# Far-row buffers four deep, first near round folded on the vector engine, one late combine per tile, and in-place mask and output

A Trainium2 kernel in raw Bass, reviewed for correctness before it was run.

## The reference

~~~python
import numpy as np
import jax
import jax.numpy as jnp
def _softmax(x, axis=-1):
    return jax.nn.softmax(x, axis=axis)
def _gelu(x):
    return jax.nn.gelu(x, approximate=True)
def _silu(x):
    return jax.nn.silu(x)
def _sigmoid(x):
    return jax.nn.sigmoid(x)
def _layernorm(x, axis=-1, eps=1e-5):
    m = jnp.mean(x, axis=axis, keepdims=True)
    v = jnp.var(x, axis=axis, keepdims=True)
    return (x - m) / jnp.sqrt(v + eps)
def _scatter_add(tgt, idx, src, axis=0):
    return tgt.at[idx].add(src)
def _segment_sum(src, seg, n):
    return jax.ops.segment_sum(src, seg, n)
kernel_name = 'mk_adj_resnorm_d1_adj_256_44df92'
def setup_inputs(seed: int = 0):
    np.random.seed(seed)
    _w = jnp.asarray
    def _rec_inputs():
        import jax
        import jax.numpy as jnp
        _gk = jax.random.key(seed)
        x = -0.0005146 + 1 * jax.random.normal(jax.random.fold_in(_gk, 1), (8, 2048, 256), jnp.float32)
        _w = (1.0 + jnp.arange(2048, dtype=jnp.float32)) ** -0.5
        _w = _w / _w.mean()
        _pij = jnp.clip(0.015625 * _w[:, None] * _w[None, :], 0.0, 1.0)
        _a = jax.random.uniform(jax.random.fold_in(_gk, 2), (8, 2048, 2048)) < _pij
        adj = _a.astype(jnp.int32)
        return x, adj
    x, adj = _rec_inputs()
    def _L0_gnn_setup():
        import jax, jax.numpy as jnp
        import numpy as np
        B, N, C, OUT, S = (4, 2048, 256, 256, 25)
        DENSITY = 0.008
        key = jax.random.key(seed)
        kA, kX, kW = jax.random.split(key, 3)
        A = jax.random.bernoulli(kA, DENSITY, (B, N, N)).astype(jnp.int32)
        X = jax.random.normal(kX, (B, N, C), dtype=jnp.float32)
        W = jax.random.normal(kW, (2 * C, OUT), dtype=jnp.float32) * np.float32(1.0 / np.sqrt(2 * C))
        b = jnp.zeros((OUT,), dtype=jnp.float32)
        return {'A': A, 'X': X, 'W': W, 'b': b}
    _L0_gnn_all = _L0_gnn_setup()
    _L0_gnn_in = {k: v for k, v in _L0_gnn_all.items() if k in ('W', 'b', )}
    del _L0_gnn_all
    return {
        "x": x,
        "adj": adj,
        "L0_gnn_W": _L0_gnn_in["W"],
        "L0_gnn_b": _L0_gnn_in["b"],
    }
def reference(x, adj, L0_gnn_W, L0_gnn_b):
    import jax
    import jax.numpy as jnp
    def _L0_gnn_ref(A, X, W, b):
        import jax, jax.numpy as jnp
        import numpy as np
        B, N, C, OUT, S = (4, 2048, 256, 256, 25)
        DENSITY = 0.008
        mask = A != 0
        neg_inf = jnp.float32(-jnp.inf)
        pri = -jnp.arange(N, dtype=jnp.float32)
        scores = jnp.where(mask, pri, neg_inf)
        vals, idx = jax.lax.top_k(scores, S)
        valid = vals > neg_inf
        feats = jax.vmap(lambda x, i: x[i])(X, idx)
        feats = jnp.where(valid[..., None], feats, neg_inf)
        agg = feats.max(axis=2)
        degree = mask.sum(axis=-1)
        agg = jnp.where((degree <= S)[..., None], jnp.maximum(agg, 0.0), agg)
        h = jnp.concatenate([X, agg], axis=-1)
        out = jax.nn.relu(jnp.einsum('bnf,fo->bno', h, W) + b)
        return out
    x = _layernorm(x + _L0_gnn_ref(adj, x, L0_gnn_W, L0_gnn_b), axis=-1)
    return x
_drawn_inputs = setup_inputs
def setup_inputs(seed=0):
    import zlib
    import numpy as np
    out = dict(_drawn_inputs(seed))
    spreads = {'L0_gnn_b': (0.0, 0.1)}
    factors = {}
    for name, (base, spread) in spreads.items():
        noise = np.random.default_rng([zlib.crc32(name.encode()), seed]).standard_normal(out[name].shape)
        drawn = base * np.exp(spread * noise) if base else spread * noise
        out[name] = jnp.asarray(drawn.astype(out[name].dtype))
    for name, factor in factors.items():
        out[name] = (out[name] * factor).astype(out[name].dtype)
    return out
~~~

## The kernel before

This version passed the check below.

Parts that the change does not touch are left out, as marked.

~~~python
from contextlib import ExitStack
import concourse.bass as bass
from concourse import mybir
P = 128
S = 25
PLAN = (
    (12, 4, 3),
    (12, 3, 3, 2, 1, 1, 1, 1),
    (9, 4, 2, 2, 2, 1, 1, 1, 1, 1),
    (8, 4, 2, 2, 1, 1, 1, 1, 1, 1, 1, 1),
    (7, 3, 3, 2, 2, 1, 1, 1, 1, 1, 1, 1),
    (6, 3, 3, 2, 2, 2, 1, 1, 1, 1, 1, 1),
    (7, 3, 2, 2, 2, 2, 1, 1, 1, 1, 1, 1),
    (6, 3, 2, 2, 2, 2, 2, 1, 1, 1, 1, 1),
    (6, 3, 2, 2, 2, 2, 2, 1, 1, 1, 1, 1),
    (6, 3, 2, 2, 2, 2, 2, 1, 1, 1, 1, 1),
    (6, 3, 2, 2, 2, 2, 2, 1, 1, 1, 1, 1),
    (6, 3, 2, 2, 2, 2, 1, 1, 1, 1, 1, 1),
    (5, 3, 2, 2, 2, 2, 2, 1, 1, 1, 1, 1),
    (6, 2, 2, 2, 2, 2, 1, 1, 1, 1, 1, 1),
    (5, 3, 2, 2, 2, 2, 1, 1, 1, 1, 1, 1),
    (5, 2, 2, 2, 2, 2, 1, 1, 1, 1, 1, 1),
)
FAR = 13
MORE = S - FAR
KEPT = 16
UNDER_WAY = 4
BEFORE_MORE = 8
EARLY = 8
WORD = 8
ROUND = 4
BUFFERS = 2
MEMBER = 128.0
PARTS = 3
LEAD = 6
PAD = 16
BANK = 512
BASE = 8
LIMITS = 65
EPS = 1e-5
BIG = 3.4028234663852886e38
ALU = mybir.AluOpType
ACT = mybir.ActivationFunctionType
AX = mybir.AxisListType
# ... lines 45 to 48 left out
def build(nc, x, x_near, x_both, adj_turned, w, bias, out):
    B, N, C = out.shape
    OUT = w.shape[1]
    TILES = B * N // P
    PG = N // P
    CHUNKS = N // P
    NW = N // WORD
    WPC = P // WORD
    CT = C // P
    KT = w.shape[0] // P
    NEAR = [sum(p) for p in PLAN]
    ROUNDS = [-(-n // ROUND) for n in NEAR]
    ROUND_SUM = sum(ROUNDS)
    ROUND_AT = [sum(ROUNDS[:t]) for t in range(PG)]
    HOTS = max(NEAR)
    NR = max(ROUNDS)
    TAKEN_SUM = ROUND_SUM - PG
    CH = max(len(p) for p in PLAN)
    CELLS = [[(c, r) for r in range(max(p)) for c in range(len(p)) if p[c] > r] for p in PLAN]
    KINDS = sorted(set(PLAN), reverse=True)
    CELL_RUNS = [(k, sum(min(b, r) for b in p), r, sum(1 for b in p if b > r))
                 for k, p in enumerate(KINDS) for r in range(p[0])]
    FIRST = 2 * BANK // P
    assert len(PLAN) == PG == CHUNKS and CT == 2 and KT == 2 * CT and PG % 8 == 0 and B % 2 == 0 and B >= 4
    assert all(list(p) == sorted(p, reverse=True) for p in PLAN)
    assert EARLY + ROUND + 1 == FAR and EARLY == 2 * ROUND and EARLY >= UNDER_WAY
    assert FAR < KEPT == 2 * WORD and x_near.shape[2] == CH and HOTS <= P // 4
    assert CH + 2 < PG - 1 and 2 + BUFFERS <= min(ROUNDS) and NR <= 6 and min(NEAR) >= ROUND and FIRST < CH <= FIRST + BANK // P
    x_rows = x.rearrange("b n c -> (b n) c")
    out_tiles = out.rearrange("b (t p) c -> (b t) p c", p=P)
    with ExitStack() as ctx:
        def sb(name, shape, dt):
            return ctx.enter_context(nc.sbuf_tensor(name, shape, dt))
        def ps(name, shape, dt):
            return ctx.enter_context(nc.psum_tensor(name, shape, dt))
        def sem(name):
            return ctx.enter_context(nc.semaphore(name))
# ... lines 86 to 109 left out
        all_col = sb("all_col", [2 * CHUNKS + 2, 1], F32)
        w_sb = sb("w_sb", [P, KT, OUT], F32)
        b_row = sb("b_row", [1, OUT], F32)
        b_parts = sb("b_parts", [1, PARTS, OUT], BF16)
        b_stack = sb("b_stack", [PARTS, OUT], BF16)
        adj_sb = sb("adj_sb", [P, 2, N], I32)
        xx_sb = sb("xx_sb", [P, 2, 2 * C], F32)
        sign = sb("sign", [P, N], BF16)
        mask_t = sb("mask_t", [P, 4, N], BF16)
        counts = sb("counts", [2 * CHUNKS + 2, 2, P], BF16)
        limit = sb("limit", [LIMITS, P], BF16)
        unfilled = sb("unfilled", [HOTS, P], BF16)
        vacant = sb("vacant", [HOTS, 4, P], F32)
        rest = sb("rest", [P, 4], F32)
        above = sb("above", [P, 2], F32)
        low = sb("low", [P, 8], F32)
        val = sb("val", [P, 4, CH * P], F16)
        far = sb("far", [P, 2, CH * P], BF16)
        hot = sb("hot", [P, 2, HOTS * P], F32)
        got = sb("got", [P, 2, FAR + ROUND, C], F32)
        got_more = sb("got_more", [P, MORE, C], F32)
        index = sb("index", [P, 4, FAR], I32)
        index_more = sb("index_more", [P, MORE], I32)
        flag = sb("flag", [1, 4], I32)
        agg = sb("agg", [P, 2, C], F32)
        agg_t = sb("agg_t", [P, 2, C], F32)
        y = sb("y", [P, 2, OUT], F32)
        total = sb("total", [P, 2], F32)
        minus_mean = sb("minus_mean", [P, 2], F32)
        squares = sb("squares", [P, OUT], BF16)
        spread = sb("spread", [P, 2], F32)
        std = sb("std", [P, 2], F32)
        rstd = sb("rstd", [P, 2], F32)
        shift = sb("shift", [P, 2], F32)
        result = sb("result", [P, 2, OUT], F32)
        heads = sb("heads", [P, 2, CH, C], F32)
        numbered = sb("numbered", [P, NW], F32)
        key = sb("key", [P, 4, NW], F32)
        key_left = sb("key_left", [P, NW], F32)
        word_top = sb("word_top", [P, 2 * KEPT], F32)
        word_int = sb("word_int", [P, 2 * KEPT], I32)
# ... lines 151 to 209 left out
        flag_by_pool = sem("flag_by_pool")
        rows_at_vec = sem("rows_at_vec")
        late_at_vec = sem("late_at_vec")
        rows_in_branch = sem("rows_in_branch")
        more_at_vec = sem("more_at_vec")
        far_begun = sem("far_begun")
        emptied = sem("emptied")
        more_ready = sem("more_ready")
        more_gathered = sem("more_gathered")
        landed = [sem(f"landed{place}") for place in range(UNDER_WAY)]
        near_ready = sem("near_ready")
        near_copied = sem("near_copied")
        near_taken = sem("near_taken")
        agg_ready = sem("agg_ready")
        at_ready = sem("at_ready")
        at_moved = sem("at_moved")
        layer_ready = sem("layer_ready")
        y_ready = sem("y_ready")
# ... lines 228 to 232 left out
        result_ready = sem("result_ready")
        stored = [sem(f"stored{i}") for i in range(2)]
        vec = sem("vec")
        CONST_FILLS = 20 + WORD
        CONST_POOL = CONST_FILLS + 6 + WORD
        def done(T):
            return T + (BASE + 1)
        def rounds_done(g, t, k):
            return g * ROUND_SUM + (ROUND_AT[t] + k + 1 + BASE)
        def taken(g, t, k):
            return g * TAKEN_SUM + (ROUND_AT[t] - t + k + BASE)
        def buffer_of(a, k):
            return (a.side * ROUND_SUM + ROUND_AT[a.t] + k) % BUFFERS
        class Tile:
            def __init__(self, pair, u, ahead):
                turn, self.t = divmod(u + ahead, PG)
                self.g = 2 * pair + turn
                self.side = turn % 2
                self.pass_ = pair + turn // 2
                self.i = self.t % 2
                self.q = self.t % 4
                self.T = 2 * PG * pair + (u + ahead)
                self.before = PG * pair + (u + ahead) // 2
                self.fixed = isinstance(pair, int)
                self.there = not self.fixed or 0 <= self.T < TILES
        def each_step(engine, step):
# ... lines 259 to 263 left out
            for u in range(1, 2 * PG + 1):
                step(B // 2 - 1, u)
        def landed_of(a, n):
            k = a.t * FAR + n
            place = k % UNDER_WAY
# ... lines 269 to 272 left out
        def _(sp):
            def load_adj(a):
                sp.dma_start(adj_sb[:, a.i, :], adj_turned[a.T]).then_inc(adj_in[a.i], 16)
            def load_x(a):
                sp.dma_start(xx_sb[:, a.i, :], x_both[a.T]).then_inc(x_in[a.i], 16)
            def step(pair, u):
                a = Tile(pair, u, 2)
                if a.there:
                    b = Tile(pair, u, 0)
                    sp.wait_ge(vacant_ready, done(a.T))
                    sp.sem_inc(vacant_begun, 1)
                    if b.there:
                        sp.wait_ge(near_taken, taken(b.g, b.t, ROUNDS[b.t] - 1))
                    sp.dma_start(hot[P - 1:P, a.i, 0:NEAR[a.t] * P].rearrange("o (s n) -> o s n", n=P),
                                 vacant[0:NEAR[a.t], a.q, :]).then_inc(vacant_in[a.i], 16)
                a = Tile(pair, u, LEAD + 2)
                if a.there:
                    sp.wait_ge(sign_ready, done(a.T - 2))
                    sp.sem_inc(adj_begun, 1)
                    load_adj(a)
                a = Tile(pair, u, 1)
                if a.there and not (a.fixed and a.T < 2):
                    sp.wait_ge(y_ready, done(a.T - 2))
                    sp.sem_inc(x_begun, 1)
                    load_x(a)
                a = Tile(pair, u, -1)
                if a.there:
                    sp.wait_ge(result_ready, done(a.T))
                    sp.sem_inc(store_begun, 1)
                    sp.dma_start(out_tiles[a.T], result[:, a.i, :]).then_inc(stored[a.i], 16)
                a = Tile(pair, u, 0)
                if a.t == PG - 1 and a.there and not (a.fixed and a.g + 2 >= B):
                    sp.wait_ge(near_ready, rounds_done(a.g, a.t, ROUNDS[a.t] - 1))
                    sp.sem_inc(heads_begun, 1)
                    sp.dma_start(heads[:, a.side, :, :], x_near[a.g + 2]).then_inc(heads_in[a.side], 16)
                if a.fixed and a.T == -3:
                    sp.wait_ge(bias_split, 5)
                    for n in range(PARTS):
                        sp.dma_start(b_stack[n:n + 1, :], b_parts[:, n, :]).then_inc(bias_in, 16)
                if a.fixed and a.T == -2:
                    sp.dma_start(heads[:, 1, :, :], x_near[1]).then_inc(heads_in[1], 16)
            for i in range(2):
                sp.sem_inc(stored[i], 16)
            load_adj(Tile(0, 0, 0))
            sp.dma_start(b_row[:], bias.rearrange("(a o) -> a o", a=1)).then_inc(bias_row_in, 16)
            load_adj(Tile(0, 1, 0))
            sp.dma_start(heads[:, 0, :, :], x_near[0]).then_inc(heads_in[0], 16)
            for T in range(2):
                load_x(Tile(0, T, 0))
            sp.dma_start(w_sb[:], w.rearrange("(k p) o -> p k o", p=P)).then_inc(weights_in, 16)
            each_step(sp, step)
            for i in range(2):
                sp.wait_ge(stored[i], 16 + 16 * (TILES // 2))
        @block.gpsimd
        def _(pool):
# ... lines 328 to 386 left out
            for k, s, r, n in CELL_RUNS:
                pool.memset(cell_of[LIMITS - 1:LIMITS, k, s:s + n], -float(r)).then_inc(cells_ready, 1)
            def gather(to, at, landed):
                pool.indirect_dma_start(
                    out=to, out_offset=None, in_=x_rows,
                    in_offset=bass.IndirectOffsetOnAxis(ap=at, axis=0)).then_inc(landed, 16)
            def gather_own(a, to, at, landed):
                pool.indirect_dma_start(
                    out=to, out_offset=None, in_=x_rows,
# ... lines 396 to 407 left out
            def step(pair, u):
                a = Tile(pair, u, 0)
                pool.wait_ge(index_ready, done(a.T))
                pool.wait_ge(emptied, done(a.T))
                pool.sem_inc(far_begun, 1)
                for s in range(FAR):
                    if s == BEFORE_MORE:
                        gather_more(Tile(pair, u, -1))
                    if u > 0 or s >= UNDER_WAY:
                        pool.wait_ge(*landed_of(a, s - UNDER_WAY))
                        pool.sem_inc(far_begun, 1)
                    gather_own(a, got[:, a.i, s, :], index[:, a.q, s:s + 1], landed_of(a, s)[0])
                if u == 2 * PG - 1:
                    for s in range(FAR - UNDER_WAY, FAR):
                        pool.wait_ge(*landed_of(a, s))
                        pool.sem_inc(far_begun, 1)
            pool.sem_inc(flag_by_pool, BASE - 1)
            pool.wait_ge(flags_clear, 1)
            with pool.Fori(0, B // 2) as pair:
                for u in range(2 * PG):
                    step(pair, u)
            gather_more(Tile(B // 2 - 1, 2 * PG - 1, 0))
        @block.scalar
        def _(act):
            def read_flag(a):
                act.wait_ge(flag_by_vec, done(a.T - 4))
                act.wait_ge(flag_by_pool, done(a.T - 4))
                act.activation(flag[:, a.q:a.q + 1], flag_ps, ACT.Copy).then_inc(flag_ready, 1)
            def read_degree(a):
                act.activation(above[:, a.i:a.i + 1], degree_ps, ACT.Sign, bias=full_col[:]).then_inc(above_ready, 1)
            def read_rest(a):
                act.wait_ge(agg_ready, done(a.T - 4))
                act.activation(rest[:, a.q:a.q + 1], vacant_ps, ACT.Copy).then_inc(rest_ready, 1)
            def read_cells(a):
                act.activation(unfilled[:], cells_ps, ACT.Relu, bias=ones_col[0:HOTS, :],
                               scale=-1.0).then_inc(unfilled_ready, 1)
            def read_counts(a):
                act.activation(counts[:, a.i, :], counts_ps, ACT.Copy).then_inc(counts_ready, 1)
            def make_limits(a):
                act.wait_ge(counts_ready, done(a.T))
# ... lines 448 to 454 left out
            def make_vacant(a):
                act.wait_ge(unfilled_ready, done(a.T))
                act.activation(vacant[:, a.q, :], unfilled[:], ACT.Sign).then_inc(vacant_ready, 1)
            def move_ranks(a, half):
                first, last = ((0, FIRST), (FIRST, CH))[half]
                act.wait_ge(ranks_in_ps, 2 * a.T + (half + 1 + BASE))
                act.wait_ge(hot_ready, done(a.T - 4))
                act.activation(val[:, a.q, first * P:last * P], z_ps[:, 0:(last - first) * P], ACT.Relu,
                               bias=rank_col[:]).then_inc(val_ready, 1)
            def take_sign(a):
                act.wait_ge(adj_in[a.i], 16 * a.before + 16)
                act.activation(sign[:], adj_sb[:, a.i, :], ACT.Sign).then_inc(sign_ready, 1)
            def make_mask(a):
                act.wait_ge(sign_ready, done(a.T))
                act.activation(mask_t[:, a.q, :], sign[:], ACT.Square).then_inc(mask_ready, 1)
            def mark_far(a):
                p = PLAN[a.t]
                act.wait_ge(val_ready, 2 * a.T + (2 + BASE))
                c = 0
                while c < len(p):
                    e = c
                    while e < len(p) and p[e] == p[c]:
                        e += 1
                    rest_of = act.activation(far[:, a.i, c * P:e * P], val[:, a.q, c * P:e * P], ACT.Sign,
                                             bias=beyond[:, p[c]:p[c] + 1])
                    c = e
                rest_of.then_inc(far_ready, 1)
            def move_numbered(a):
                act.wait_ge(bits_ready, done(a.T))
                act.activation(numbered[:], bits_ps[:, 1, :], ACT.Copy).then_inc(numbered_ready, 1)
            def copy_first_round(a):
                act.wait_ge(near_ready, rounds_done(a.g, a.t, 0))
                act.wait_ge(agg_ready, done(a.T - 2))
                act.activation(got[:, a.i, FAR:FAR + ROUND, :], near_ps[:, buffer_of(a, 0), :, :],
                               ACT.Copy).then_inc(near_copied, 1)
            def empty_far(a):
                act.wait_ge(agg_ready, done(a.T - 2))
                act.activation(got[:, a.i, 0:FAR, :].rearrange("p q c -> p (q c)"),
                               ones_col[:].to_broadcast([P, FAR * C]), ACT.Copy, scale=-BIG).then_inc(emptied, 1)
            def move_agg(a):
                act.wait_ge(at_ready, done(a.T))
                act.activation(agg_t[:, a.i, :], at_ps, ACT.Copy).then_inc(at_moved, 1)
            def deviate(a):
                at = slice(a.i, a.i + 1)
                act.wait_ge(y_ready, done(a.T))
                act.activation(minus_mean[:, at], total[:, at], ACT.Copy, scale=-1.0 / OUT).then_inc(mean_ready, 1)
                act.wait_ge(mean_ready, done(a.T))
                act.activation(squares[:], y[:, a.i, :], ACT.Square, bias=minus_mean[:, at],
                               accum_out=spread[:, at]).then_inc(spread_ready, 1)
                act.wait_ge(spread_ready, done(a.T))
                act.activation(std[:, at], spread[:, at], ACT.Sqrt, bias=eps_col[:],
                               scale=1.0 / OUT).then_inc(std_ready, 1)
            def finish(a):
                at = slice(a.i, a.i + 1)
                act.wait_ge(rstd_ready, done(a.T))
                act.activation(shift[:, at], minus_mean[:, at], ACT.Copy, scale=rstd[:, at]).then_inc(shift_ready, 1)
                act.wait_ge(stored[a.i], 16 * a.before + 16)
                act.wait_ge(shift_ready, done(a.T))
                act.activation(result[:, a.i, :], y[:, a.i, :], ACT.Identity, bias=shift[:, at],
                               scale=rstd[:, at]).then_inc(result_ready, 1)
            def step(pair, u):
                a0, a1, a2, a3, a4, a5 = (Tile(pair, u, k) for k in range(6))
                last, next = Tile(pair, u, -1), Tile(pair, u, LEAD)
                if a1.there:
                    copy_first_round(a1)
                if a2.there or a5.there:
                    act.wait_ge(small_in_ps, done(a5.T))
                if a2.there:
                    read_flag(a2)
                if a4.there:
                    read_degree(a4)
                if a3.there:
                    read_rest(a3)
                if a4.there:
                    read_cells(a4)
# ... lines 530 to 535 left out
                if last.there:
                    deviate(last)
                if a5.there:
                    move_ranks(a5, 0)
                if next.there:
                    take_sign(next)
                if a5.there:
                    move_ranks(a5, 1)
                if a3.there:
                    move_numbered(a3)
                if a0.there:
                    move_agg(a0)
                if a2.there:
                    empty_far(a2)
                if last.there:
                    finish(last)
                if a5.there:
                    mark_far(a5)
                if next.there:
                    make_mask(next)
                if a0.fixed and a0.T == -LEAD:
                    act.wait_ge(bias_row_in, 16)
                    act.activation(b_parts[:, 0, :], b_row[:], ACT.Copy).then_inc(bias_split, 1)
                if a0.fixed and a0.T == 1 - LEAD:
                    act.wait_ge(bias_split, 2)
                    act.activation(b_parts[:, 1, :], b_row[:], ACT.Copy).then_inc(bias_split, 1)
                if a0.fixed and a0.T == 2 - LEAD:
                    act.wait_ge(bias_split, 4)
                    act.activation(b_parts[:, 2, :], b_row[:], ACT.Copy).then_inc(bias_split, 1)
            for count in (sign_ready, mask_ready, counts_ready, limit_ready, flag_ready, above_ready, low_ready,
                          rest_ready, unfilled_ready, vacant_ready, val_ready, far_ready, numbered_ready, near_copied,
                          at_moved, mean_ready,
                          spread_ready, std_ready, shift_ready, result_ready, emptied):
                act.sem_inc(count, BASE)
            act.wait_ge(const_pool, CONST_POOL + 2)
            act.wait_ge(cells_ready, 4)
            act.wait_ge(flags_clear, 1)
            each_step(act, step)
        @block.tensor
        def _(pe):
# ... lines 576 to 579 left out
            def sum_vacant(a):
                pe.wait_ge(vacant_ready, done(a.T))
                return pe.matmul(vacant_ps, vacant[0:NEAR[a.t], a.q, :], ones_col[0:NEAR[a.t], :], start=True,
                                 stop=True, skip_group_check=True)
# ... lines 584 to 589 left out
            def count(a):
                pe.wait_ge(mask_ready, done(a.T))
                for c in range(CHUNKS):
                    mm = pe.matmul(counts_ps, later_b[:, 2 * (CHUNKS - 1 - c):2 * (2 * CHUNKS - c)],
# ... lines 594 to 596 left out
            def rank(a, half):
                first, last = ((0, FIRST), (FIRST, CH))[half]
                pe.wait_ge(val_ready, 2 * a.T + (half + BASE))
                for c in range(first, last, BANK // P):
                    n = min(BANK // P, last - c) * P
# ... lines 602 to 605 left out
            def words(a):
                near_chunks = len(PLAN[a.t])
                pe.wait_ge(far_ready, done(a.T))
                pe.wait_ge(key_ready, done(a.T - 1))
                pe.matmul(bits_ps[:, 1, :], one_b[:], word_rank[:], start=True, stop=False, skip_group_check=True)
# ... lines 611 to 620 left out
            def near(a, k):
                if k >= ROUNDS[a.t]:
                    return
                if k == 0:
                    pe.wait_ge(hot_ready, done(a.T))
                    pe.wait_ge(vacant_in[a.i], 16 * a.before + 16)
                    pe.wait_ge(heads_in[a.side], 16 * a.pass_ + 16)
                if k == BUFFERS:
                    pe.wait_ge(near_copied, done(a.T))
                else:
                    pe.wait_ge(near_taken, taken(a.g, a.t, k - BUFFERS if k > BUFFERS else k + 1 - BUFFERS))
                for s in range(k * ROUND, min((k + 1) * ROUND, NEAR[a.t])):
                    c = CELLS[a.t][s][0]
                    mm = pe.matmul(near_ps[:, buffer_of(a, k), s - k * ROUND:s - k * ROUND + 1, :],
                                   hot[:, a.i, s * P:(s + 1) * P], heads[:, a.side, c, None, :], start=True,
                                   stop=True, skip_group_check=True)
                mm.then_inc(near_ready, 1)
            def turn_agg(a):
                for c in range(CT):
                    mm = pe.transpose(at_ps[:, c * P:(c + 1) * P], agg[:, a.i, c * P:(c + 1) * P], ident_f[:])
                mm.then_inc(at_ready, 1)
            def layer(a):
                pe.wait_ge(at_moved, done(a.T))
                pe.wait_ge(x_in[a.i], 16 * a.before + 16)
                if a.fixed and a.T == 0:
                    pe.wait_ge(weights_in, 16)
# ... lines 647 to 654 left out
            def step(pair, u):
                a0, a1, a2, a3, a4, a5 = (Tile(pair, u, k) for k in range(6))
                last = Tile(pair, u, -1)
                if a2.there or a5.there:
                    if last.there:
                        pe.wait_ge(y_ready, done(last.T))
                    if a4.there:
                        pe.wait_ge(counts_ready, done(a4.T))
# ... lines 663 to 680 left out
                if a0.there:
                    if a5.there:
                        pe.wait_ge(counts_ready, done(a5.T))
                    elif a4.there:
                        pe.wait_ge(unfilled_ready, done(a4.T))
                    elif a3.there:
                        pe.wait_ge(rest_ready, done(a3.T))
                    elif a2.there:
                        pe.wait_ge(flag_ready, done(a2.T))
                    if last.there:
                        pe.wait_ge(y_ready, done(last.T))
                    pe.wait_ge(agg_ready, done(a0.T))
                    turn_agg(a0)
                    layer(a0)
# ... lines 695 to 707 left out
        def _(dve):
            marks = [0]
            more_count = dve.alloc_register("more_count")
            dve.reg_mov(more_count, 0)
            def mark(ins):
                ins.then_inc(vec, 1)
                marks[0] += 1
                return marks[0]
            def after(m):
                dve.wait_ge(vec, m)
            def restart():
# ... lines 719 to 729 left out
                one_hot.then_inc(hot_ready, 1)
            def take_near(a, k):
                if k >= ROUNDS[a.t]:
                    return
                n = min(ROUND, NEAR[a.t] - k * ROUND)
                dve.wait_ge(near_ready, rounds_done(a.g, a.t, k))
                if k == 1:
                    dve.wait_ge(near_copied, done(a.T))
                else:
                    dve.wait_ge(near_taken, taken(a.g, a.t, k - 1))
                dve.tensor_tensor(got[:, a.i, FAR:FAR + n, :], near_ps[:, buffer_of(a, k), 0:n, :],
                                  got[:, a.i, FAR:FAR + n, :], ALU.max).then_inc(near_taken, 1)
            def words_of(n):
                m = mark(dve.tensor_copy(word_int[:, 0:n], word_top[:, 0:n]))
                dve.tensor_tensor(score[:, 0:n, :], word_top[:, 0:n, None].to_broadcast([P, n, WORD]),
                                  behind[:, 0:n, :], ALU.add)
                after(m)
                m = mark(dve.tensor_tensor(bits_on[:, 0:n, :], word_int[:, 0:n, None].to_broadcast([P, n, WORD]),
                                           bit_of[:, 0:n, :], ALU.bitwise_and))
                after(m)
                return mark(dve.scalar_tensor_tensor(
                    cand[:, 0:n * WORD], bits_on[:, 0:n, :].rearrange("p a b -> p (a b)"), 0.0,
                    score[:, 0:n, :].rearrange("p a b -> p (a b)"), ALU.is_gt, ALU.mult))
            def within(to, of, j, a):
                at = NEAR[a.t] + j
                return dve.scalar_tensor_tensor(to, places[:, at:at + of.shape[1]], rest[:, a.q:a.q + 1], of,
                                                ALU.is_lt, ALU.mult)
            def row_of(to, at, a):
                return dve.tensor_scalar(to, at, -1.0 / 256, row_base[:, bass.ds(a.g, 1)], ALU.mult, ALU.add)
            def find(a, middle):
                dve.wait_ge(numbered_ready, done(a.T))
                dve.scalar_tensor_tensor(key[:, a.q, :], bits_ps[:, 0, :], 256.0 * WORD * NW, numbered[:], ALU.mult,
                                         ALU.min).then_inc(key_ready, 1)
                after(marks[0])
                dve.wait_ge(key_ready, done(a.T))
# ... lines 765 to 778 left out
                after(m)
                dve.wait_ge(rest_ready, done(a.T))
                within(top[:, a.q, :], first_far[:], 0, a).then_inc(over_ready, 1)
                dve.wait_ge(over_ready, done(a.T))
                row_of(index[:, a.q, :], top[:, a.q, 0:FAR], a).then_inc(index_ready, 1)
            def find_more(a):
                m = mark(dve.max(word_top[:, 0:8], key[:, a.q, :]))
                after(m)
                m = mark(dve.match_replace(key_left[:], word_top[:, 0:8], key[:, a.q, :], 0.0))
                for r in range(8, 2 * KEPT, 8):
# ... lines 789 to 791 left out
                    if r + 8 < 2 * KEPT:
                        m = mark(dve.match_replace(key_left[:], word_top[:, r:r + 8], key_left[:], 0.0))
                m = words_of(2 * KEPT)
                for r in range(0, 2 * KEPT, 8):
                    after(m)
                    m = mark(dve.max(first_more[:, r:r + 8], cand[:]))
                    after(m)
                    if r + 8 < 2 * KEPT:
                        m = mark(dve.match_replace(cand[:], first_more[:, r:r + 8], cand[:], 0.0))
                m = mark(within(top_more[:], first_more[:, FAR:S], FAR, a))
                after(m)
                row_of(index_more[:], top_more[:], a).then_inc(more_ready, 1)
            def combine_early(a):
                dve.wait_ge(flag_ready, done(a.T))
                dve.sem_inc(flag_at_vec, 1)
                overflow = dve.value_load(flag[0:1, a.q:a.q + 1])
                dve.sem_inc(flag_by_vec, 1)
                before = marks[0]
                with dve.If(overflow != 0):
                    find_more(a)
                    for s in range(FAR - UNDER_WAY, FAR):
                        dve.wait_ge(*landed_of(a, s))
                    dve.sem_inc(rows_in_branch, 1)
                    dve.reg_add(more_count, more_count, 16 * MORE)
                    dve.wait_ge(more_gathered, dve.snap(more_count, min_val=16 * MORE, max_val=16 * MORE * TILES))
                    dve.sem_inc(more_at_vec, 1)
                    m = mark(dve.tensor_tensor(got[:, a.i, 0:MORE, :], got[:, a.i, 0:MORE, :], got_more[:], ALU.max))
                    after(m)
                    dve.sem_clear(vec)
                    if before:
                        dve.sem_inc(vec, before)
                marks[0] = before
                dve.wait_ge(near_taken, taken(a.g, a.t, ROUNDS[a.t] - 1))
                for s in range(EARLY - UNDER_WAY, EARLY):
                    dve.wait_ge(*landed_of(a, s))
                dve.sem_inc(rows_at_vec, 1)
                m = mark(dve.tensor_tensor(got[:, a.i, 0:ROUND, :], got[:, a.i, 0:ROUND, :],
                                           got[:, a.i, ROUND:EARLY, :], ALU.max))
                after(m)
                mark(dve.tensor_tensor(got[:, a.i, 0:ROUND, :], got[:, a.i, 0:ROUND, :],
                                       got[:, a.i, FAR:FAR + ROUND, :], ALU.max))
            def combine_late(a):
                k = a.t % 8
                for s in range(FAR - UNDER_WAY, FAR):
                    dve.wait_ge(*landed_of(a, s))
                dve.sem_inc(late_at_vec, 1)
                if marks[0]:
                    after(marks[0])
                m = mark(dve.tensor_tensor(got[:, a.i, 0:ROUND, :], got[:, a.i, 0:ROUND, :],
                                           got[:, a.i, EARLY:EARLY + ROUND, :], ALU.max))
                after(m)
                m = mark(dve.tensor_tensor(got[:, a.i, 0:2, :], got[:, a.i, 0:2, :], got[:, a.i, 2:4, :], ALU.max))
                after(m)
                m = mark(dve.tensor_tensor(got[:, a.i, 0, :], got[:, a.i, 0, :], got[:, a.i, FAR - 1, :], ALU.max))
                after(m)
                dve.wait_ge(low_ready, done(a.T))
                dve.scalar_tensor_tensor(agg[:, a.i, :], got[:, a.i, 0, :], low[:, k:k + 1], got[:, a.i, 1, :],
                                         ALU.max, ALU.max).then_inc(agg_ready, 1)
            def residual(a):
                dve.wait_ge(layer_ready, done(a.T))
                dve.scalar_tensor_tensor(y[:, a.i, :], layer_ps, 0.0, xx_sb[:, a.i, 0:C], ALU.max, ALU.add,
                                         accum_out=total[:, a.i:a.i + 1]).then_inc(y_ready, 1)
            def invert(a):
                dve.wait_ge(std_ready, done(a.T))
                dve.reciprocal(rstd[:, a.i:a.i + 1], std[:, a.i:a.i + 1]).then_inc(rstd_ready, 1)
            def step(pair, u):
                a0, a1, a2, a3, a4 = (Tile(pair, u, k) for k in range(5))
                last = Tile(pair, u, -1)
                def fifth():
                    if a1.there:
                        take_near(a1, 4)
                if last.there:
                    residual(last)
                if a1.there:
                    take_near(a1, 1)
                if a0.there:
                    combine_late(a0)
                if last.there:
                    invert(last)
                if a1.there:
                    take_near(a1, 2)
                    take_near(a1, 3)
                if a2.there:
                    mark_cells(a2)
                if a3.there:
                    find(a3, fifth)
                else:
                    fifth()
                if a1.there:
                    take_near(a1, 5)
                    combine_early(a1)
                if a0.t % 4 == 0:
                    restart()
            for count in (hot_ready, key_ready, over_ready, index_ready, flag_by_vec, near_taken, agg_ready,
                          y_ready, rstd_ready):
                dve.sem_inc(count, BASE)
            dve.wait_ge(const_pool, CONST_POOL + 2)
            dve.tensor_reduce(pack_f[:], pack_tmp[:], AX.X, ALU.add).then_inc(const_vec, 1)
# ... lines 890 to 900 left out
def kernel(**inputs):
# ... lines 902 to 905 left out
    B, N, C = x.shape
    T, H = N // P, C // P
# ... lines 908 to 924 left out
    for name, a in laid.items():
        arrays[f"in_{name}"] = a
        args.append(nc.dram_tensor(f"in_{name}", a.shape, mybir.dt.from_np(a.dtype), kind="ExternalInput").ap())
    out = nc.dram_tensor("out", x.shape, F32, kind="ExternalOutput").ap()
# ... lines 929 to 931 left out
~~~

## The change

The first near round no longer goes through a scalar-engine copy. The vector engine takes its maximum directly against the first four gathered rows into a new `nearest` buffer, and one `combine` per tile replaces the early and late halves. `got` grows to four slots, so emptying and gathering run further ahead, and the residual moves into the tile's own step. The extra SBUF is partly paid for by building the mask in place in `mask_t` and normalising in place in `y`, which drops `sign` and `result`.

~~~diff
--- before.py
+++ after.py
@@ -25,9 +25,8 @@
 MORE = S - FAR
 KEPT = 16
 UNDER_WAY = 4
 BEFORE_MORE = 8
-EARLY = 8
 WORD = 8
 ROUND = 4
 BUFFERS = 2
 MEMBER = 128.0
@@ -61,20 +60,19 @@
     ROUND_SUM = sum(ROUNDS)
     ROUND_AT = [sum(ROUNDS[:t]) for t in range(PG)]
     HOTS = max(NEAR)
     NR = max(ROUNDS)
-    TAKEN_SUM = ROUND_SUM - PG
     CH = max(len(p) for p in PLAN)
     CELLS = [[(c, r) for r in range(max(p)) for c in range(len(p)) if p[c] > r] for p in PLAN]
     KINDS = sorted(set(PLAN), reverse=True)
     CELL_RUNS = [(k, sum(min(b, r) for b in p), r, sum(1 for b in p if b > r))
                  for k, p in enumerate(KINDS) for r in range(p[0])]
     FIRST = 2 * BANK // P
     assert len(PLAN) == PG == CHUNKS and CT == 2 and KT == 2 * CT and PG % 8 == 0 and B % 2 == 0 and B >= 4
     assert all(list(p) == sorted(p, reverse=True) for p in PLAN)
-    assert EARLY + ROUND + 1 == FAR and EARLY == 2 * ROUND and EARLY >= UNDER_WAY
+    assert FAR == 3 * ROUND + 1 and UNDER_WAY == ROUND and MORE == 3 * ROUND
     assert FAR < KEPT == 2 * WORD and x_near.shape[2] == CH and HOTS <= P // 4
-    assert CH + 2 < PG - 1 and 2 + BUFFERS <= min(ROUNDS) and NR <= 6 and min(NEAR) >= ROUND and FIRST < CH <= FIRST + BANK // P
+    assert CH + 2 < PG - 1 and BUFFERS <= min(ROUNDS) and NR <= 6 and min(NEAR) >= ROUND and FIRST < CH <= FIRST + BANK // P
     x_rows = x.rearrange("b n c -> (b n) c")
     out_tiles = out.rearrange("b (t p) c -> (b t) p c", p=P)
     with ExitStack() as ctx:
         def sb(name, shape, dt):
@@ -113,9 +111,8 @@
         b_parts = sb("b_parts", [1, PARTS, OUT], BF16)
         b_stack = sb("b_stack", [PARTS, OUT], BF16)
         adj_sb = sb("adj_sb", [P, 2, N], I32)
         xx_sb = sb("xx_sb", [P, 2, 2 * C], F32)
-        sign = sb("sign", [P, N], BF16)
         mask_t = sb("mask_t", [P, 4, N], BF16)
         counts = sb("counts", [2 * CHUNKS + 2, 2, P], BF16)
         limit = sb("limit", [LIMITS, P], BF16)
         unfilled = sb("unfilled", [HOTS, P], BF16)
@@ -125,9 +122,10 @@
         low = sb("low", [P, 8], F32)
         val = sb("val", [P, 4, CH * P], F16)
         far = sb("far", [P, 2, CH * P], BF16)
         hot = sb("hot", [P, 2, HOTS * P], F32)
-        got = sb("got", [P, 2, FAR + ROUND, C], F32)
+        got = sb("got", [P, 4, FAR, C], F32)
+        nearest = sb("nearest", [P, 2, ROUND, C], F32)
         got_more = sb("got_more", [P, MORE, C], F32)
         index = sb("index", [P, 4, FAR], I32)
         index_more = sb("index_more", [P, MORE], I32)
         flag = sb("flag", [1, 4], I32)
@@ -140,9 +138,8 @@
         spread = sb("spread", [P, 2], F32)
         std = sb("std", [P, 2], F32)
         rstd = sb("rstd", [P, 2], F32)
         shift = sb("shift", [P, 2], F32)
-        result = sb("result", [P, 2, OUT], F32)
         heads = sb("heads", [P, 2, CH, C], F32)
         numbered = sb("numbered", [P, NW], F32)
         key = sb("key", [P, 4, NW], F32)
         key_left = sb("key_left", [P, NW], F32)
@@ -217,9 +214,8 @@
         more_ready = sem("more_ready")
         more_gathered = sem("more_gathered")
         landed = [sem(f"landed{place}") for place in range(UNDER_WAY)]
         near_ready = sem("near_ready")
-        near_copied = sem("near_copied")
         near_taken = sem("near_taken")
         agg_ready = sem("agg_ready")
         at_ready = sem("at_ready")
         at_moved = sem("at_moved")
@@ -238,10 +234,8 @@
         def done(T):
             return T + (BASE + 1)
         def rounds_done(g, t, k):
             return g * ROUND_SUM + (ROUND_AT[t] + k + 1 + BASE)
-        def taken(g, t, k):
-            return g * TAKEN_SUM + (ROUND_AT[t] - t + k + BASE)
         def buffer_of(a, k):
             return (a.side * ROUND_SUM + ROUND_AT[a.t] + k) % BUFFERS
         class Tile:
             def __init__(self, pair, u, ahead):
@@ -281,9 +275,9 @@
                     b = Tile(pair, u, 0)
                     sp.wait_ge(vacant_ready, done(a.T))
                     sp.sem_inc(vacant_begun, 1)
                     if b.there:
-                        sp.wait_ge(near_taken, taken(b.g, b.t, ROUNDS[b.t] - 1))
+                        sp.wait_ge(near_taken, rounds_done(b.g, b.t, ROUNDS[b.t] - 1))
                     sp.dma_start(hot[P - 1:P, a.i, 0:NEAR[a.t] * P].rearrange("o (s n) -> o s n", n=P),
                                  vacant[0:NEAR[a.t], a.q, :]).then_inc(vacant_in[a.i], 16)
                 a = Tile(pair, u, LEAD + 2)
                 if a.there:
@@ -298,9 +292,9 @@
                 a = Tile(pair, u, -1)
                 if a.there:
                     sp.wait_ge(result_ready, done(a.T))
                     sp.sem_inc(store_begun, 1)
-                    sp.dma_start(out_tiles[a.T], result[:, a.i, :]).then_inc(stored[a.i], 16)
+                    sp.dma_start(out_tiles[a.T], y[:, a.i, :]).then_inc(stored[a.i], 16)
                 a = Tile(pair, u, 0)
                 if a.t == PG - 1 and a.there and not (a.fixed and a.g + 2 >= B):
                     sp.wait_ge(near_ready, rounds_done(a.g, a.t, ROUNDS[a.t] - 1))
                     sp.sem_inc(heads_begun, 1)
@@ -415,9 +409,9 @@
                         gather_more(Tile(pair, u, -1))
                     if u > 0 or s >= UNDER_WAY:
                         pool.wait_ge(*landed_of(a, s - UNDER_WAY))
                         pool.sem_inc(far_begun, 1)
-                    gather_own(a, got[:, a.i, s, :], index[:, a.q, s:s + 1], landed_of(a, s)[0])
+                    gather_own(a, got[:, a.q, s, :], index[:, a.q, s:s + 1], landed_of(a, s)[0])
                 if u == 2 * PG - 1:
                     for s in range(FAR - UNDER_WAY, FAR):
                         pool.wait_ge(*landed_of(a, s))
                         pool.sem_inc(far_begun, 1)
@@ -462,12 +456,12 @@
                 act.activation(val[:, a.q, first * P:last * P], z_ps[:, 0:(last - first) * P], ACT.Relu,
                                bias=rank_col[:]).then_inc(val_ready, 1)
             def take_sign(a):
                 act.wait_ge(adj_in[a.i], 16 * a.before + 16)
-                act.activation(sign[:], adj_sb[:, a.i, :], ACT.Sign).then_inc(sign_ready, 1)
+                act.activation(mask_t[:, a.q, :], adj_sb[:, a.i, :], ACT.Sign).then_inc(sign_ready, 1)
             def make_mask(a):
                 act.wait_ge(sign_ready, done(a.T))
-                act.activation(mask_t[:, a.q, :], sign[:], ACT.Square).then_inc(mask_ready, 1)
+                act.activation(mask_t[:, a.q, :], mask_t[:, a.q, :], ACT.Square).then_inc(mask_ready, 1)
             def mark_far(a):
                 p = PLAN[a.t]
                 act.wait_ge(val_ready, 2 * a.T + (2 + BASE))
                 c = 0
@@ -481,16 +475,11 @@
                 rest_of.then_inc(far_ready, 1)
             def move_numbered(a):
                 act.wait_ge(bits_ready, done(a.T))
                 act.activation(numbered[:], bits_ps[:, 1, :], ACT.Copy).then_inc(numbered_ready, 1)
-            def copy_first_round(a):
-                act.wait_ge(near_ready, rounds_done(a.g, a.t, 0))
-                act.wait_ge(agg_ready, done(a.T - 2))
-                act.activation(got[:, a.i, FAR:FAR + ROUND, :], near_ps[:, buffer_of(a, 0), :, :],
-                               ACT.Copy).then_inc(near_copied, 1)
             def empty_far(a):
-                act.wait_ge(agg_ready, done(a.T - 2))
-                act.activation(got[:, a.i, 0:FAR, :].rearrange("p q c -> p (q c)"),
+                act.wait_ge(agg_ready, done(a.T - 4))
+                act.activation(got[:, a.q, :, :].rearrange("p q c -> p (q c)"),
                                ones_col[:].to_broadcast([P, FAR * C]), ACT.Copy, scale=-BIG).then_inc(emptied, 1)
             def move_agg(a):
                 act.wait_ge(at_ready, done(a.T))
                 act.activation(agg_t[:, a.i, :], at_ps, ACT.Copy).then_inc(at_moved, 1)
@@ -507,17 +496,14 @@
             def finish(a):
                 at = slice(a.i, a.i + 1)
                 act.wait_ge(rstd_ready, done(a.T))
                 act.activation(shift[:, at], minus_mean[:, at], ACT.Copy, scale=rstd[:, at]).then_inc(shift_ready, 1)
-                act.wait_ge(stored[a.i], 16 * a.before + 16)
                 act.wait_ge(shift_ready, done(a.T))
-                act.activation(result[:, a.i, :], y[:, a.i, :], ACT.Identity, bias=shift[:, at],
+                act.activation(y[:, a.i, :], y[:, a.i, :], ACT.Identity, bias=shift[:, at],
                                scale=rstd[:, at]).then_inc(result_ready, 1)
             def step(pair, u):
                 a0, a1, a2, a3, a4, a5 = (Tile(pair, u, k) for k in range(6))
                 last, next = Tile(pair, u, -1), Tile(pair, u, LEAD)
-                if a1.there:
-                    copy_first_round(a1)
                 if a2.there or a5.there:
                     act.wait_ge(small_in_ps, done(a5.T))
                 if a2.there:
                     read_flag(a2)
@@ -544,10 +530,10 @@
                 if a3.there:
                     move_numbered(a3)
                 if a0.there:
                     move_agg(a0)
-                if a2.there:
-                    empty_far(a2)
+                if a3.there:
+                    empty_far(a3)
                 if last.there:
                     finish(last)
                 if a5.there:
                     mark_far(a5)
@@ -562,9 +548,9 @@
                 if a0.fixed and a0.T == 2 - LEAD:
                     act.wait_ge(bias_split, 4)
                     act.activation(b_parts[:, 2, :], b_row[:], ACT.Copy).then_inc(bias_split, 1)
             for count in (sign_ready, mask_ready, counts_ready, limit_ready, flag_ready, above_ready, low_ready,
-                          rest_ready, unfilled_ready, vacant_ready, val_ready, far_ready, numbered_ready, near_copied,
+                          rest_ready, unfilled_ready, vacant_ready, val_ready, far_ready, numbered_ready,
                           at_moved, mean_ready,
                           spread_ready, std_ready, shift_ready, result_ready, emptied):
                 act.sem_inc(count, BASE)
             act.wait_ge(const_pool, CONST_POOL + 2)
@@ -624,12 +610,9 @@
                 if k == 0:
                     pe.wait_ge(hot_ready, done(a.T))
                     pe.wait_ge(vacant_in[a.i], 16 * a.before + 16)
                     pe.wait_ge(heads_in[a.side], 16 * a.pass_ + 16)
-                if k == BUFFERS:
-                    pe.wait_ge(near_copied, done(a.T))
-                else:
-                    pe.wait_ge(near_taken, taken(a.g, a.t, k - BUFFERS if k > BUFFERS else k + 1 - BUFFERS))
+                pe.wait_ge(near_taken, rounds_done(a.g, a.t, k - BUFFERS))
                 for s in range(k * ROUND, min((k + 1) * ROUND, NEAR[a.t])):
                     c = CELLS[a.t][s][0]
                     mm = pe.matmul(near_ps[:, buffer_of(a, k), s - k * ROUND:s - k * ROUND + 1, :],
                                    hot[:, a.i, s * P:(s + 1) * P], heads[:, a.side, c, None, :], start=True,
@@ -732,14 +715,18 @@
                 if k >= ROUNDS[a.t]:
                     return
                 n = min(ROUND, NEAR[a.t] - k * ROUND)
                 dve.wait_ge(near_ready, rounds_done(a.g, a.t, k))
-                if k == 1:
-                    dve.wait_ge(near_copied, done(a.T))
-                else:
-                    dve.wait_ge(near_taken, taken(a.g, a.t, k - 1))
-                dve.tensor_tensor(got[:, a.i, FAR:FAR + n, :], near_ps[:, buffer_of(a, k), 0:n, :],
-                                  got[:, a.i, FAR:FAR + n, :], ALU.max).then_inc(near_taken, 1)
+                if k == 0:
+                    for s in range(ROUND):
+                        dve.wait_ge(*landed_of(a, s))
+                    dve.sem_inc(rows_at_vec, 1)
+                    dve.tensor_tensor(nearest[:, a.i, :, :], near_ps[:, buffer_of(a, 0), :, :], got[:, a.q, 0:ROUND, :],
+                                      ALU.max).then_inc(near_taken, 1)
+                    return
+                dve.wait_ge(near_taken, rounds_done(a.g, a.t, k - 1))
+                dve.tensor_tensor(nearest[:, a.i, 0:n, :], near_ps[:, buffer_of(a, k), 0:n, :],
+                                  nearest[:, a.i, 0:n, :], ALU.max).then_inc(near_taken, 1)
             def words_of(n):
                 m = mark(dve.tensor_copy(word_int[:, 0:n], word_top[:, 0:n]))
                 dve.tensor_tensor(score[:, 0:n, :], word_top[:, 0:n, None].to_broadcast([P, n, WORD]),
                                   behind[:, 0:n, :], ALU.add)
@@ -800,9 +787,9 @@
                         m = mark(dve.match_replace(cand[:], first_more[:, r:r + 8], cand[:], 0.0))
                 m = mark(within(top_more[:], first_more[:, FAR:S], FAR, a))
                 after(m)
                 row_of(index_more[:], top_more[:], a).then_inc(more_ready, 1)
-            def combine_early(a):
+            def more_rows(a):
                 dve.wait_ge(flag_ready, done(a.T))
                 dve.sem_inc(flag_at_vec, 1)
                 overflow = dve.value_load(flag[0:1, a.q:a.q + 1])
                 dve.sem_inc(flag_by_vec, 1)
@@ -814,42 +801,41 @@
                     dve.sem_inc(rows_in_branch, 1)
                     dve.reg_add(more_count, more_count, 16 * MORE)
                     dve.wait_ge(more_gathered, dve.snap(more_count, min_val=16 * MORE, max_val=16 * MORE * TILES))
                     dve.sem_inc(more_at_vec, 1)
-                    m = mark(dve.tensor_tensor(got[:, a.i, 0:MORE, :], got[:, a.i, 0:MORE, :], got_more[:], ALU.max))
+                    m = mark(dve.tensor_tensor(got[:, a.q, ROUND:3 * ROUND, :], got[:, a.q, ROUND:3 * ROUND, :],
+                                               got_more[:, 0:2 * ROUND, :], ALU.max))
+                    after(m)
+                    m = mark(dve.tensor_tensor(got[:, a.q, ROUND:2 * ROUND, :], got[:, a.q, ROUND:2 * ROUND, :],
+                                               got_more[:, 2 * ROUND:MORE, :], ALU.max))
                     after(m)
                     dve.sem_clear(vec)
                     if before:
                         dve.sem_inc(vec, before)
                 marks[0] = before
-                dve.wait_ge(near_taken, taken(a.g, a.t, ROUNDS[a.t] - 1))
-                for s in range(EARLY - UNDER_WAY, EARLY):
-                    dve.wait_ge(*landed_of(a, s))
-                dve.sem_inc(rows_at_vec, 1)
-                m = mark(dve.tensor_tensor(got[:, a.i, 0:ROUND, :], got[:, a.i, 0:ROUND, :],
-                                           got[:, a.i, ROUND:EARLY, :], ALU.max))
-                after(m)
-                mark(dve.tensor_tensor(got[:, a.i, 0:ROUND, :], got[:, a.i, 0:ROUND, :],
-                                       got[:, a.i, FAR:FAR + ROUND, :], ALU.max))
-            def combine_late(a):
+            def combine(a):
                 k = a.t % 8
+                two, three = got[:, a.q, ROUND:2 * ROUND, :], got[:, a.q, 2 * ROUND:3 * ROUND, :]
                 for s in range(FAR - UNDER_WAY, FAR):
                     dve.wait_ge(*landed_of(a, s))
                 dve.sem_inc(late_at_vec, 1)
-                if marks[0]:
-                    after(marks[0])
-                m = mark(dve.tensor_tensor(got[:, a.i, 0:ROUND, :], got[:, a.i, 0:ROUND, :],
-                                           got[:, a.i, EARLY:EARLY + ROUND, :], ALU.max))
-                after(m)
-                m = mark(dve.tensor_tensor(got[:, a.i, 0:2, :], got[:, a.i, 0:2, :], got[:, a.i, 2:4, :], ALU.max))
-                after(m)
-                m = mark(dve.tensor_tensor(got[:, a.i, 0, :], got[:, a.i, 0, :], got[:, a.i, FAR - 1, :], ALU.max))
+                m = mark(dve.tensor_tensor(two, two, three, ALU.max))
+                after(m)
+                dve.wait_ge(near_taken, rounds_done(a.g, a.t, ROUNDS[a.t] - 1))
+                m = mark(dve.tensor_tensor(nearest[:, a.i, :, :], nearest[:, a.i, :, :], two, ALU.max))
+                after(m)
+                m = mark(dve.tensor_tensor(nearest[:, a.i, 0:2, :], nearest[:, a.i, 0:2, :], nearest[:, a.i, 2:4, :],
+                                           ALU.max))
+                after(m)
+                m = mark(dve.tensor_tensor(nearest[:, a.i, 0, :], nearest[:, a.i, 0, :], got[:, a.q, FAR - 1, :],
+                                           ALU.max))
                 after(m)
                 dve.wait_ge(low_ready, done(a.T))
-                dve.scalar_tensor_tensor(agg[:, a.i, :], got[:, a.i, 0, :], low[:, k:k + 1], got[:, a.i, 1, :],
-                                         ALU.max, ALU.max).then_inc(agg_ready, 1)
+                dve.scalar_tensor_tensor(agg[:, a.i, :], nearest[:, a.i, 0, :], low[:, k:k + 1],
+                                         nearest[:, a.i, 1, :], ALU.max, ALU.max).then_inc(agg_ready, 1)
             def residual(a):
                 dve.wait_ge(layer_ready, done(a.T))
+                dve.wait_ge(stored[a.i], 16 * a.before + 16)
                 dve.scalar_tensor_tensor(y[:, a.i, :], layer_ps, 0.0, xx_sb[:, a.i, 0:C], ALU.max, ALU.add,
                                          accum_out=total[:, a.i:a.i + 1]).then_inc(y_ready, 1)
             def invert(a):
                 dve.wait_ge(std_ready, done(a.T))
@@ -859,14 +845,11 @@
                 last = Tile(pair, u, -1)
                 def fifth():
                     if a1.there:
                         take_near(a1, 4)
-                if last.there:
-                    residual(last)
                 if a1.there:
+                    take_near(a1, 0)
                     take_near(a1, 1)
-                if a0.there:
-                    combine_late(a0)
                 if last.there:
                     invert(last)
                 if a1.there:
                     take_near(a1, 2)
@@ -876,11 +859,14 @@
                 if a3.there:
                     find(a3, fifth)
                 else:
                     fifth()
+                if a0.there:
+                    residual(a0)
                 if a1.there:
                     take_near(a1, 5)
-                    combine_early(a1)
+                    more_rows(a1)
+                    combine(a1)
                 if a0.t % 4 == 0:
                     restart()
             for count in (hot_ready, key_ready, over_ready, index_ready, flag_by_vec, near_taken, agg_ready,
                           y_ready, rstd_ready):
~~~

## The check

The check is the build for the chip, then a run in the instruction-level simulator with its race detector on. The run must end, and the outputs must be finite and agree with the reference within bounds. The ways it can end:

A. it passes
B. a data race: two accesses to the same memory (SBUF, PSUM or DRAM) that nothing orders, a PSUM bank conflict among them
C. a semaphore race: a wait that different increments can meet, or an increment or clear that is not ordered with a wait and can change what the wait sees
D. deadlock or hang: instructions wait on each other for ever, whether the build finds the cycle, the simulator stops, or the run times out
E. NaN or inf turns up in an output or on the way
F. wrong values: finite, but they differ from the reference by more than the check allows
G. a read of memory that was never written or still holds another tile's data, or an access out of bounds
H. the build refuses the kernel: no space, an operand or instruction that the hardware rules do not allow, or a check of the builder such as low-precision accumulation
I. the chip stops the program with an error

## The review, before the run

Notation: in step T, `a1` is tile T+1, and so on.

**near_ps and near_taken.** Every round now increments `near_taken`, round 0 included, so `rounds_done` counts it exactly. PE waits `rounds_done(a.g, a.t, k - BUFFERS)`. Global round n therefore needs n-1 takes, which means the last user of its buffer is done. The first wait is BASE-1 = 7, and the vector engine's initial increment of 8 meets it. ROUNDS are 5 or 6, so `fifth` and round 5 agree with the early return. SP's wait before the `hot` row DMA uses the same count.

**nearest.** Round 0 writes all four rows, so nothing unwritten is read. Round k waits for take k-1. `combine` waits for the last round and then uses `after(m)` between dependent steps. Tile T+1 reuses the slot of T-1. `residual(T-1)` waited for `layer_ready`, which follows `agg_ready(T-1)`.

**got.** `empty_far(a3)` waits `agg_ready, done(a.T - 4)`, which follows every read of that slot. Gathers wait for `emptied`. Round 0 waits for rows 0 to 3. `combine` waits for rows 9 to 12, which are four distinct `landed` places. Pool issues row s only after row s-4 landed, so these waits cover rows 4 to 8 too. The maximum covers rows 0-3, 4-7, 8-11 and 12. The overflow branch folds `got_more` 0-7 into rows 4-11 and 8-11 into rows 4-7, all twelve rows, with waits.

**agg.** `combine(T+1)` reuses the slot of T-1. `residual(a0)` runs earlier in the same step and waits for `layer_ready(T)`, so `turn_agg(T-1)` is finished.

**y in place.** `residual` waits `stored[a.i] >= 16 * a.before + 16`: the initial 16 plus each earlier store of that parity. That store follows `result_ready`, so `total` and `rstd` are free as well. `finish` runs after `deviate` has read `y`.

**mask_t in place.** `take_sign(T+6)` overwrites the slot of T+2 earlier than before. In step T-1, `move_numbered` waited for `bits_ready(T+2)`, which comes after `words(T+2)`. `small_in_ps` of step T also precedes it. Count readers wait for `mask_ready`, after the square.

**Ordering lost with `copy_first_round`.** Scalar-engine writes to `vacant`, `val`, `far`, `numbered` and `rest` still follow their readers through `small_in_ps`, `hot_ready`, `bits_ready` and `agg_ready`.

**Deadlock.** The new edge is `residual(T)` waiting for `layer(T)` in one step. That layer needs `agg_ready(T)` from step T-1, `x_in(T)` loaded after `y_ready(T-2)`, and scalar work that needs nothing from vector step T but takes 0 and 1 of tile T+1, which come before `residual`. Near round 5 needs only take 3, which comes before `residual`. The store of T-2 needs `invert(T-2)` in step T-1. The overflow branch for T+1 needs Pool to start T+2, whose index and emptying come from step T-1. `low_ready(T+1)` is wanted one step sooner. `low` derives from `above`, which is read at `a4`, so there is slack.

**vec.** `combine` leaves only awaited marks. The loop still starts just after `restart`, with marks at zero. `after(marks[0])` in `find` may then be a wait for zero, which already occurred in the prologue at tile 0.

**Small bank.** PE still waits `y_ready(last)` and `counts_ready` before rewriting it.

**Least trusted: SBUF space.** `got` goes from 34,816 to 53,248 bytes per partition and `nearest` adds 8,192. Removing `sign` and `result` returns 6,144. The net is +20,480. The visible large tensors, plus the word scratch at presumed 4-byte types, come to about 206,300 bytes. The Trainium skill's page on SBUF gives about 208 KiB usable, or 212,992 bytes. The unseen constants look like 4 to 6 KB, so it should fit narrowly. Dropping exactly those two buffers is consistent with that.

Shapes and numerics are unchanged: maxima are exact in any order, and the Sign and Square steps are the same.

Chances: A 0.81, B 0.04, C 0.02, D 0.03, E 0.01, F 0.02, G 0.01, H 0.05, I 0.01.
Forecast: A

## The result

The version passed the check. It also gave the right result on a Trainium2 chip.

## Why

The run settles that the build accepted the kernel, the race detector found nothing, and the values agreed. What follows is why the lines shown give that.

**Round counts.** Each executed `take_near` now increments `near_taken` exactly once. In the old code round 0 counted on `near_copied` instead. PE waits `rounds_done(a.g, a.t, k - BUFFERS)`. For the first round of all that is -2 + 1 + 8 = 7, and the second needs 8. The initial `BASE` of 8 meets both. The third needs 9, which is the first real take, and that take frees the buffer about to be written. In general, global round n needs n - 1 takes, so round n - 2, the last user of its buffer, has been read. Had the old `taken` formula stayed in one of these waits, the count would have been at least one too small for each earlier tile, and PE could have overwritten a buffer still being read.

**`got`, four deep.** In the scalar engine's step T, `empty_far(a3)` writes the slot of tile T - 1. It waits `agg_ready, done(a.T - 4)`, which is tile T - 1's own combine. The first four waits come to 5, 6, 7 and 8, all met by `BASE`. Emptying, gathering, round 0, the overflow branch and `combine` all index with `a.q`. One `a.i` left behind would have used the wrong slot for two tiles in four.

**Landed rows.** Round 0 waits for rows 0 to 3. `combine` waits for rows 9 to 12, which fall in four different places of `landed`. Pool issues row s only after row s - 4 has landed, so rows 4 to 8 are covered as well.

**Overflow rows.** The branch takes `got_more` 0-7 into rows 4-11, then 8-11 into rows 4-7, with `after(m)` between. Both write rows 4-7. The Trainium skill's page on VectorE's perf modes says that the drain between two vector instructions does not make a read after a write safe, so the wait is needed.

**`y` in place.** `residual` now waits `stored[a.i], 16 * a.before + 16`. For tile 2 that is 32: the initial 16 and the store of tile 0. Had this wait been dropped when it left `finish`, the residual could have overwritten rows that the store was still reading.

**`mask_t` in place.** `take_sign` of tile T + 6 writes the slot of tile T + 2. The scalar engine had already waited in step T - 1 for `bits_ready` of T + 2, in `move_numbered`. `count` waits for `mask_ready`, so it never sees the sign before its square.

**No cycle.** In the vector engine's step T, `find(a3, fifth)` stands before `residual(a0)`, and `combine(a1)` after it. The residual waits for `layer(T)`, which waits for `at_moved(T)`. In the scalar engine's step, `move_numbered(a3)` stands before `move_agg(a0)`, so `find` gets its input first. `layer` also needs `agg_ready(T)`, which the vector engine gave in step T - 1. The store of T - 2 needs `invert(T - 2)`, also in step T - 1. In the lines shown, nothing that the residual waits for stands behind it.

**Space.** `got` and `nearest` add 26,624 bytes per partition, and dropping `sign` and `result` returns 6,144. The build accepted the net 20,480; how much is left is not shown.

**Not settled.** The bodies of `restart`, `gather_more`, `make_low` or its like, and the rest of `words` are left out, so their part rests on the pass alone. No run with one of these waits removed is shown, so the slips named here are not run. Nothing shows whether the overflow branch was taken.

## On a chip

The version also gave the right result on a Trainium2 chip, so values are confirmed for that run only. The Trainium skill's page on VectorE's perf modes reports, as measured on silicon, stale reads between dependent vector instructions with no wait between them; in the code `combine` and the overflow branch place `after(m)` or a `near_taken` wait between such steps. How other timings or other inputs behave on the chip is not run.

## The review in hindsight

The forecast of A was right. The deciding steps were the semaphore count, "Global round n therefore needs n-1 takes, which means the last user of its buffer is done", and the trace of the edge `residual(T)` waiting for `layer(T)` back to producers that stand earlier.

Two steps were thinner than the rest. The space figure added a guessed 4 to 6 KB for allocations that are left out, so it could only make a refusal unlikely; the review said as much by naming it least trusted. The claim that `low_ready(T+1)` has slack was inferred from `read_degree(a4)`, since the lines that make `low` are left out.

The review also passed over the reuse of `got_more`, which the branch now reads in two instructions. The visible lines support it: both reads end with `after(m)`, and the next `index_more` is made only by a later `find_more` on the same engine.

## What to carry to other kernels

When an instruction moves from one engine to another and its semaphore goes away, recompute every wait on the counters that remain, starting with the first trips against the initial increments. When a separate output buffer is dropped and work is done in place, the wait that guarded the old buffer has to move to the first writer of the new one, as `stored` did here. When a step is moved within an engine's order, list what its new wait needs and check that each producer stands ahead of anything that waits for the step itself. Dependent vector instructions need a wait or an explicit drain between them, so a split of one instruction into two overlapping ones needs one too.
